# A change to a kernel

A Trainium2 kernel in raw Bass. Each change is traced through the code before it is run; then its result is given, and at the end why.

## The inputs

The reference program's inputs, by name, type and shape:

~~~text
L0_attn_x: float32 [1, 2048, 512]
L0_attn_w_qkv: float32 [1536, 512]
L0_attn_b_qkv: float32 [1536]
L0_attn_w_out: float32 [512, 512]
L0_attn_b_out: float32 [512]
L0_ffn_gate_W_packed: int32 [4096, 256]
L0_ffn_gate_scales: float32 [4096, 16]
L0_ffn_up_W_packed: int32 [4096, 256]
L0_ffn_up_scales: float32 [4096, 16]
L0_ffn_down_W_packed: int32 [512, 2048]
L0_ffn_down_scales: float32 [512, 128]
~~~

## The kernel

This version passes the check below. Parts that the changes do not touch are left out, as marked.

~~~python
from contextlib import ExitStack
import concourse.bass as bass
from concourse import mybir
ALU = mybir.AluOpType
ACT = mybir.ActivationFunctionType
AX = mybir.AxisListType
F32 = mybir.dt.float32
F32R = mybir.dt.float32r
F16 = mybir.dt.float16
BF16 = mybir.dt.bfloat16
I32 = mybir.dt.int32
P = 128
TOKENS = 2048
D = 512
KT = D // P
TB = 512
# ... lines 17 to 22 left out
GATE, UP, DOWN = 0, 1, 2
FP4_BLOCK = 32
SCALE_ROWS = 8
# ... lines 26 to 33 stand in the diff
GELU_A = 0.044715
GELU_C = 0.7978845608028654
FFN_BACK = CODE * CODE * CODE * 0.25
# ... lines 37 to 39 left out
def cols(i, n):
    return slice(i * n, (i + 1) * n)
def split_products(pe, out, w_high, w_low, x_high, x_low, first, last):
    pe.matmul(out, w_high, x_high, start=first, stop=False, skip_group_check=True)
    pe.matmul(out, w_high, x_low, start=False, stop=False, skip_group_check=True)
    return pe.matmul(out, w_low, x_high, start=False, stop=last, skip_group_check=True)
QUARTERS = TB // P
def quarter(j):
    return slice(j * HD, (j + 1) * HD)
class NormConstants:
    def __init__(self, nc, ctx):
        self.averager = ctx.enter_context(nc.sbuf_tensor("averager", [P, HD], F32))
        self.eps = ctx.enter_context(nc.sbuf_tensor("eps", [P, 1], F32))
        self.spreaders = ctx.enter_context(nc.sbuf_tensor("spreaders", [P, QUARTERS, P], F32))
        self.mean = ctx.enter_context(nc.sbuf_tensor("mean", [P, P], F32))
        self.std = ctx.enter_context(nc.sbuf_tensor("std", [P, P], F32))
        self.ready = ctx.enter_context(nc.semaphore("constants_ready"))
    def fill(self, dve):
# ... lines 58 to 61 left out
        for j in range(QUARTERS):
            dve.memset(self.spreaders[j * HD:j * HD + 1, j, :], 1.0).then_inc(self.ready, 1)
    def wait(self, engine):
        engine.wait_ge(self.ready, 3 + QUARTERS)
class Norm:
    def __init__(self, nc, ctx, tag, x, x_high, x_low, centred, squares, constants, mean_bank, var_bank, x_loaded):
        def sem(name):
            return ctx.enter_context(nc.semaphore(f"{tag}_{name}"))
# ... lines 70 to 87 left out
    def quarter_sums(self, pe, bank, tile, k):
        for j in range(QUARTERS):
            last = pe.matmul(bank[quarter(j), 0:P], self.averager[:], tile[:, cols(j, P)],
                             start=(k == 0), stop=(k == KT - 1), skip_group_check=True)
        return last
    def spread(self, pe, bank, quarters):
        for j in range(QUARTERS):
            last = pe.matmul(bank[:, cols(j, P)], self.spreaders[:, j, :], quarters[:], start=True, stop=True,
                             skip_group_check=True)
        return last
    def sums(self, pe, tb):
# ... lines 99 to 102 left out
        for k in range(KT):
            last = self.quarter_sums(pe, self.mean_bank[tb % 2], self.x[:, k, cols(tb, TB)], k)
        last.then_inc(self.sums_ready, 1)
    def take_mean(self, act, tb):
# ... lines 107 to 109 left out
        act.activation(self.mean[:], self.mean_bank[tb % 2][:, 0:P], ACT.Copy).then_inc(self.mean_taken, 1)
    def spread_mean(self, pe, tb):
        pe.wait_ge(self.mean_taken, tb + 1)
        self.spread(pe, self.mean_bank[tb % 2], self.mean).then_inc(self.mean_ready, 1)
# ... lines 114 to 127 left out
    def variance(self, pe, tb):
        if tb >= 2:
            pe.wait_ge(self.normed_ready, KT * (tb - 1))
        for k in range(KT):
            pe.wait_ge(self.squares_ready, KT * tb + k + 1)
            last = self.quarter_sums(pe, self.var_bank[tb % 2], self.squares[:, k, :], k)
        last.then_inc(self.variance_ready, 1)
# ... lines 135 to 140 left out
    def invert(self, dve, tb):
        dve.wait_ge(self.std_ready, tb + 1)
        dve.reciprocal(self.std[:], self.std[:]).then_inc(self.rstd_ready, 1)
    def spread_inverse(self, pe, tb):
        pe.wait_ge(self.rstd_ready, tb + 1)
        self.spread(pe, self.var_bank[tb % 2], self.std).then_inc(self.spread_ready, 1)
    def scale(self, dve, tb):
        dve.wait_ge(self.spread_ready, tb + 1)
        for k in range(KT):
            tile = self.centred[tb % 2][:, k, :]
            dve.tensor_tensor(tile, tile, self.var_bank[tb % 2], ALU.mult).then_inc(self.normed_ready, 1)
# ... lines 152 to 156 left out
    def low(self, pool, tb):
        for k in range(KT):
            pool.wait_ge(self.high_ready, KT * tb + k + 1)
            pool.tensor_tensor(self.x_low[:, k, cols(tb, TB)], self.centred[tb % 2][:, k, :],
                               f32(self.x_high[:, k, cols(tb, TB)]), ALU.subtract).then_inc(self.low_ready, 1)
def ffn(nc, tag, x, bank, constants, packed, scales, x_in, x_out):
    with ExitStack() as ctx:
        def sb(name, shape, dtype):
            return ctx.enter_context(nc.sbuf_tensor(f"{tag}_{name}", shape, dtype))
        def sem(name):
            return ctx.enter_context(nc.semaphore(f"{tag}_{name}"))
# ... lines 168 to 173 left out
        with ExitStack() as overlaid:
            def norm_sb(name, shape):
                return overlaid.enter_context(nc.sbuf_tensor(f"{tag}_{name}", shape, F32))
# ... lines 177 to 209 left out
        block = ctx.enter_context(nc.Block())
        @block.sync
        def _(sp):
# ... lines 213 to 217 left out
            if x_in is not None:
                sp.dma_start(x[:, :, cols(0, TB)], x_in[:, :, cols(0, TB)]).then_inc(x_loaded[0], 16)
            for piece in range(NPIECE):
                load_words(0, piece)
            if x_in is not None:
                for tb in range(1, NTB):
                    sp.dma_start(x[:, :, cols(tb, TB)], x_in[:, :, cols(tb, TB)]).then_inc(x_loaded[tb], 16)
# ... lines 225 to 228 left out
            if x_out is not None:
                for tb in range(NTB):
                    for k in range(KT):
                        st = NTB * (NGROUP - 1) + tb
                        sp.wait_ge(down_free, KT * st + KT + k + 1)
                        sp.dma_start(x_out[:, k, cols(tb, TB)], x[:, k, cols(tb, TB)]).then_inc(stored, 16)
                sp.wait_ge(stored, 16 * NTB * KT)
        @block.tensor
        def _(pe):
            def gate_up_part(gg, s, tb, m, piece, first=False, norm=False):
# ... lines 239 to 243 left out
                for k in range(KT):
# ... lines 245 to 248 left out
                    last = split_products(
# ... lines 250 to 252 left out
                if piece == UP:
                    last.then_inc(gate_up_ready, 1)
# ... lines 255 to 260 left out
            def down(gg, s, tb):
# ... lines 262 to 264 left out
                for k in range(KT):
                    pe.wait_ge(down_free, 32 * gg + (16 * s + 4 * tb + k + 1))
                    for m in range(2):
                        last = split_products(
# ... lines 269 to 271 left out
                    last.then_inc(down_ready, 1)
# ... lines 273 to 321 left out
        def _(dve):
            def unpack(gg, s, piece, first=False):
# ... lines 324 to 342 left out
                dve.tensor_tensor(weight[:, q % 2, :, :], halves,
                                  word_scales[:, piece, :].unsqueeze(1).broadcast_to([P, 2, PIECE]),
                                  ALU.mult).then_inc(weight_ready, 1)
# ... lines 346 to 361 left out
            def add_down(gg, s, tb):
                for k in range(KT):
                    dve.wait_ge(down_ready, 32 * gg + (16 * s + 4 * tb + k + 1))
                    dve.scalar_tensor_tensor(out=x[:, k, cols(tb, TB)], in0=down_bank[k],
                                             scalar=FFN_BACK, in1=x[:, k, cols(tb, TB)],
                                             op0=ALU.mult, op1=ALU.add).then_inc(down_free, 1)
# ... lines 368 to 419 left out
        def _(act):
# ... lines 421 to 425 left out
            def gelu_tiles(gg, s, tb, tiles=range(2), after_down=None):
                for m in tiles:
# ... lines 428 to 436 left out
                    act.activation(inner[:, tb % 2, m, 0, :], product[m], ACT.Copy).then_inc(inner_high_ready, 1)
# ... lines 438 to 478 left out
            with act.Fori(1, NGROUP // 2 - 1) as gg:
# ... lines 480 to 483 left out
        @block.gpsimd
        def _(pool):
# ... lines 486 to 490 left out
            def gelu_tiles(gg, s, tb, tiles=range(2)):
                for m in tiles:
# ... lines 493 to 520 left out
            group(0, 1, False)
            with pool.Fori(1, NGROUP // 2 - 1) as gg:
                group(gg, 0, False)
# ... lines 524 to 556 stand in the diff
         for item in [("chunk", t)] + ([("rows", ROWS_AT[t])] if t in ROWS_AT else [])]
# ... lines 558 to 563 stand in the diff
        return ITEMS_BEFORE.index(item)
    return len(ITEMS_BEFORE) + len(ITEMS) * during + ITEMS.index(item)
def item_at(place):
# ... lines 567 to 572 left out
class Heads:
    STACK = 3 * HD
    ROWS = STACK + 2
    LOAD = 7 * 16
    def __init__(self, nc, ctx, max_bank, qk_parts, v_parts):
        def sb(name, shape, dtype):
            return ctx.enter_context(nc.sbuf_tensor(name, shape, dtype))
        def sem(name):
            return ctx.enter_context(nc.semaphore(name))
        self.queries, self.keys, self.values = [], [], []
        with ExitStack() as overlaid:
            self.norm_centred = overlaid.enter_context(nc.sbuf_tensor("qkv_centred", [P, 2, KT, TB], F32))
        self.add_slot(nc, ctx)
        self.max_bank, self.qk_parts, self.v_parts = max_bank, qk_parts, v_parts
# ... lines 587 to 592 stand in the diff
        self.key_mask = sb("key_mask", [P, P], F32)
        self.query_mask = sb("query_mask", [P, TB], F32)
        self.masked = sb("masked", [P, 2, TB], F32)
        self.token = sb("token", [P, len(DIAGONAL)], F32)
        self.key_mask_b = sb("key_mask_b", [P, P], BF16)
        with ExitStack() as overlaid:
            self.wv = overlaid.enter_context(nc.sbuf_tensor("wv", [P, KT, D], F32))
# ... lines 600 to 605 stand in the diff
        self.max_scores_ready = sem("max_scores_ready")
        self.max_taken = sem("max_taken")
        self.max_steps = sem("max_steps")
        self.max_parts_ready = sem("max_parts_ready")
        self.rows_in_bank = sem("rows_in_bank")
        self.rows_ready = sem("rows_ready")
    def add_slot(self, nc, ctx):
# ... lines 613 to 622 stand in the diff
                         self.qk_parts[part, bass.ds(h * HD, HD), :]).then_inc(self.loaded[i], 16)
# ... lines 624 to 630 stand in the diff
        if before < 0:
            return
        (kind, j), s = item_at(before)
        if kind == "chunk":
            pe.wait_ge(self.max_taken, 120 * hp + (SLOTS * s + j + 1))
        else:
            pe.wait_ge(self.rows_ready, 12 * hp + (NTB * s + RANK[j] + 1))
    def max_chunk(self, pe, hp, s, m):
# ... lines 639 to 643 left out
        width = TB if c < b else (qt % 4 + 1) * P
        out = self.max_bank[max_bank_of(s, ("chunk", m))]
        last = pe.matmul(out[:, 0:width], self.queries[i][0:self.STACK, cols(qt, P)],
                         self.keys[i][0:self.STACK, c * TB:c * TB + width], start=True, stop=True,
                         skip_group_check=True)
        last.then_inc(self.max_scores_ready, 1)
    def rows(self, pe, hp, s, b, alone=False):
        pe.wait_ge(self.max_parts_ready, 12 * hp + (4 * s + RANK[b] + 1))
        if not alone:
            self.wait_for_max_bank(pe, hp, s, ("rows", b))
        for j in range(4):
            last = pe.matmul(self.max_bank[max_bank_of(s, ("rows", b))][0:2, cols(j, P)],
                             self.max_parts[:, b % 2, j, :], self.ident_r[:],
                             start=True, stop=True, skip_group_check=True)
        last.then_inc(self.rows_in_bank, 1)
    def take_max(self, dve, hp, s, m):
        b, qt, c = CHUNKS[m]
        dve.wait_ge(self.max_scores_ready, 120 * hp + (SLOTS * s + m + 1))
        width = TB if c < b else (qt % 4 + 1) * P
        scores = self.max_bank[max_bank_of(s, ("chunk", m))][:, 0:width]
# ... lines 664 to 666 left out
        else:
            d = DIAGONAL.index(m)
            if d >= 2:
                dve.wait_ge(self.max_taken, 120 * hp + (SLOTS * s + DIAGONAL[d - 2] + 1))
            elif s >= 1:
                dve.wait_ge(self.max_taken, 120 * hp + (SLOTS * (s - 1) + DIAGONAL[d - 2] + 1))
            dve.memset(self.token[:, d:d + 1], 0.0)
            dve.tensor_tensor_reduce(out=self.masked[:, d % 2, 0:width], in0=scores, in1=self.query_mask[:, TB - width:TB],
                                     scale=1.0, scalar=MASKED, op0=ALU.add, op1=ALU.max,
                                     accum_out=chunk_max).then_inc(self.max_taken, 1)
    def split_max(self, dve, hp, s, b):
        n = 4 * s + RANK[b]
        dve.wait_ge(self.max_taken, 120 * hp + (SLOTS * s + LAST_CHUNK[b] + 1))
# ... lines 680 to 688 left out
    def store_rows(self, act, hp, s, b):
        act.wait_ge(self.rows_in_bank, 12 * hp + (4 * s + RANK[b] + 1))
        act.activation(self.queries[s % 3][self.STACK:self.ROWS, cols(b, TB)],
                       self.max_bank[max_bank_of(s, ("rows", b))][0:2, :], ACT.Copy).then_inc(self.rows_ready, 1)
# ... lines 693 to 701 left out
def project_in(nc, x, bank, constants, w_v, b_v, w_qk, b_qk, qk_parts, v_parts, heads):
    with ExitStack() as ctx:
        def sb(name, shape, dtype):
            return ctx.enter_context(nc.sbuf_tensor(name, shape, dtype))
        def sem(name):
            return ctx.enter_context(nc.semaphore(name))
        ITEM_BANKS = 4
# ... lines 709 to 736 left out
        block = ctx.enter_context(nc.Block())
        @block.sync
        def _(sp):
# ... lines 740 to 743 left out
            for tt in range(TT):
                sp.wait_ge(full_ready, tt + 1)
                sp.dma_start(v_parts[:, :, tt, :].rearrange("h p c -> p h c"),
                             f32(parts[:, tt % ITEM_BANKS, 0, :]).rearrange("p (h c) -> p h c", c=HD))\
                  .then_inc(stored[tt % ITEM_BANKS], 16)
            def store_tile(ep, s, tb):
                sp.wait_ge(part_low_ready, 8 * ep + (4 * s + tb + 1))
                sp.dma_start(
                    qk_parts[:, bass.ds(P * ep + s * D, P), cols(tb, TB)].rearrange("l e t -> e l t"),
# ... lines 753 to 756 left out
            for i in range(ITEM_BANKS):
                sp.wait_ge(stored[i], 16 * (TT + 2 * NTB) // ITEM_BANKS)
# ... lines 759 to 763 left out
            with sp.Fori(2, NTILES // 2) as ep:
# ... lines 765 to 767 left out
            for s in range(ITEM_BANKS):
                sp.wait_ge(stored[s], 16 * (TT + NTILES * NTB) // ITEM_BANKS)
        @block.tensor
        def _(pe):
            def value_items(tts):
                for tt in tts:
# ... lines 774 to 776 left out
                    for k in range(KT):
                        if token_tile == 0:
                            pe.wait_ge(n.low_ready, KT * tb + k + 1)
                        pe.matmul(bank[tt % ITEM_BANKS], x_high[:, k, cols(tt, P)], wv_high[:, k, :],
                                  start=(k == 0), stop=False)
                        pe.matmul(bank[tt % ITEM_BANKS], x_low[:, k, cols(tt, P)], wv_high[:, k, :],
                                  start=False, stop=False)
                        last = pe.matmul(bank[tt % ITEM_BANKS], x_high[:, k, cols(tt, P)], wv_low[:, k, :],
                                         start=False, stop=(k == KT - 1))
                    last.then_inc(item_ready, 1)
            n.sums(pe, 0)
            n.spread_mean(pe, 0)
            n.sums(pe, 1)
            n.spread_mean(pe, 1)
            n.variance(pe, 0)
            n.sums(pe, 2)
            n.spread_mean(pe, 2)
            n.spread_inverse(pe, 0)
            n.sums(pe, 3)
# ... lines 796 to 809 left out
            value_items(range(10, TT))
            for ep in range(NTILES // 2):
                for s in range(2):
                    pe.wait_ge(wt_low_ready, 2 * ep + (s + 1))
                    for tb in range(NTB):
                        pe.wait_ge(full_ready, 8 * ep + (TT + 4 * s + tb - ITEM_BANKS + 1))
                        for k in range(KT):
                            last = split_products(pe, bank[tb], wt_high[s][:, k, :], wt_low[s][:, k, :],
                                                  x_high[:, k, cols(tb, TB)], x_low[:, k, cols(tb, TB)],
                                                  k == 0, k == KT - 1)
                        last.then_inc(item_ready, 1)
# ... lines 821 to 827 stand in the diff
        @block.vector
        def _(dve):
# ... lines 830 to 856 left out
            value_items(range(10, TT))
# ... lines 858 to 860 left out
            dve.tensor_copy(heads.ident_r[:], heads.ident[:]).then_inc(heads.constants_ready, 1)
            dve.tensor_copy(heads.ident_b[:], heads.ident[:]).then_inc(heads.constants_ready, 1)
            dve.tensor_copy(heads.key_mask_b[:], heads.key_mask[:]).then_inc(heads.constants_ready, 1)
            for ep in range(NTILES // 2):
                for s in range(2):
                    for tb in range(NTB):
                        i = TT + 4 * s + tb
# ... lines 868 to 873 left out
                        for kind, j in head_items_after(ep, s, tb):
                            if kind == "chunk":
# ... lines 876 to 878 left out
        @block.scalar
        def _(act):
            def tile_high(ep, s):
                act.wait_ge(item_ready, 8 * ep + (TT + 4 * (s - 1)))
                act.activation(wt_high[s][:], wt[:, bass.ds(2 * ep + s, 1), :, :].rearrange("p o k c -> p (o k) c"),
                               ACT.Copy).then_inc(wt_high_ready, 1)
            def pair(ep, last_pair):
                for s in range(2):
                    if not (last_pair and s == 1):
                        tile_high(ep + s, 1 - s)
                    for tb in range(NTB):
                        i = TT + 4 * s + tb
                        act.wait_ge(full_ready, 8 * ep + (i + 1))
                        act.wait_ge(stored[tb], 32 * ep + 16 * (i // ITEM_BANKS))
                        act.activation(parts[:, tb, 0, :], full[:, tb % 2, :], ACT.Copy)\
                           .then_inc(part_high_ready, 1)
                        for kind, j in head_items_after(ep, s, tb):
                            if kind == "rows":
# ... lines 897 to 900 left out
            act.activation(wv_high[:], wv[:], ACT.Copy).then_inc(wv_high_ready, 1)
# ... lines 902 to 914 left out
            act.activation(wt_high[0][:], wt[:, 0, :, :], ACT.Copy).then_inc(wt_high_ready, 1)
            n.standard_deviation(act, 3)
            n.high(act, 3)
            for ep in range(NTILES // 2):
                pair(ep, ep == NTILES // 2 - 1)
        @block.gpsimd
        def _(pool):
            def tile_low(ep, s):
                pool.wait_ge(wt_high_ready, 2 * ep + (s + 1))
                pool.tensor_tensor(wt_low[s][:],
                                   wt[:, bass.ds(2 * ep + s, 1), :, :].rearrange("p o k c -> p (o k) c"),
                                   f32(wt_high[s][:]), ALU.subtract)\
                    .then_inc(wt_low_ready, 1)
            def pair(ep, last_pair):
# ... lines 929 to 953 left out
            with pool.Fori(0, NTILES // 2 - 1) as ep:
                pair(ep, False)
            pair(NTILES // 2 - 1, True)
HPT = P // HD
EARLY_HEADS = range(0, HEADS - HPT)
# ... lines 959 to 977 stand in the diff
            return ctx.enter_context(nc.sbuf_tensor(name, shape, dtype))
        def sem(name):
            return ctx.enter_context(nc.semaphore(name))
        self.wo_high = sb("wo_high", [P, KT, D], F32R)
        with ExitStack() as overlaid:
            self.wo = overlaid.enter_context(nc.sbuf_tensor("wo", [P, KT, D], F32))
        self.wo_low = sb("wo_low", [P, KT, D], F32R)
        self.out_bias = sb("out_bias", [P, KT], F32)
        self.inverse_all = sb("inverse_all", [P, HEADS * TOKENS // P], F32)
        with ExitStack() as overlaid:
            self.from_heads = overlaid.enter_context(nc.sbuf_tensor("from_heads", [P, UNITS, TB], F32))
        self.normed_low = sb("normed_low", [P, UNITS, TB], F32R)
        self.normed_high = sb("normed_high", [P, UNITS, TB], F32R)
        self.inverse = sb("inverse", [P, UNITS, TB], F32)
        self.last_inverse = sb("last_inverse", [P, TB], F32)
# ... lines 993 to 999 left out
        self.unit_loaded = [sem(f"unit_loaded{i}") for i in range(UNITS)]
        self.scaled = sem("scaled")
        self.last_inverse_ready = sem("last_inverse_ready")
# ... lines 1003 to 1010 left out
    def rows(self, n):
        return P - HD if STEPS[n][1] == LATE_K else P
def load_from_heads(queue, o, o_heads, n):
    b, k = STEPS[n]
    queue.dma_start(o.from_heads[0:o.rows(n), n % UNITS, :], o_heads[k * P:k * P + o.rows(n), cols(b, TB)])\
         .then_inc(o.unit_loaded[n % UNITS], 16)
def load_inverse(queue, o, inverses, n):
    b, k = STEPS[n]
    heads = o.rows(n) // HD
    queue.dma_start(o.inverse[0:o.rows(n), n % UNITS, :],
                    inverses[k * HPT:k * HPT + heads, cols(b, TB)].unsqueeze(1).broadcast_to([heads, HD, TB]))\
         .then_inc(o.unit_loaded[n % UNITS], 16)
def move_sums(queue, o, dram, heads, to_chip, moved):
    tile, per_row = o.inverse_tile(heads)
    rows = dram[heads[0]:heads[-1] + 1].rearrange("h t -> (h t)").rearrange("(a t) -> a t", t=per_row)
    queue.dma_start(tile if to_chip else rows, rows if to_chip else tile).then_inc(moved, 16)
def attention(nc, x, bank, o_heads, sums, inverses, w_out, b_out, heads, o):
    with ExitStack() as ctx:
        def sb(name, shape, dtype):
            return ctx.enter_context(nc.sbuf_tensor(name, shape, dtype))
        def sem(name):
            return ctx.enter_context(nc.semaphore(name))
# ... lines 1033 to 1065 stand in the diff
            store(HEADS - 4, 0)
            heads.load(sp, HEADS - 1, 0)
            wait_for_stores(len(EARLY_HEADS))
            move_sums(sp, o, sums, EARLY_HEADS, True, o.sums_loaded)
            for n in range(UNITS):
                load_from_heads(sp, o, o_heads, n)
            store(HEADS - 4, 1)
# ... lines 1073 to 1075 left out
            for n in range(UNITS):
                load_inverse(sp, o, inverses, n)
            store(HEADS - 4, 2)
            wait_for_stores(LAST)
            move_sums(sp, o, sums, LATE_HEADS, True, o.sums_loaded)
# ... lines 1081 to 1083 left out
            for n in range(UNITS, len(STEPS)):
                sp.wait_ge(o.tile_done, KT * (n - UNITS + 1))
                load_from_heads(sp, o, o_heads, n)
                load_inverse(sp, o, inverses, n)
        @block.tensor
        def _(pe):
# ... lines 1090 to 1101 stand in the diff
                width = (b + 1) * TB - q0
                last = pe.matmul(score_bank_of(s, u)[:, 0:width], keys[i][0:ROWS, cols(kt, P)],
                                 queries[i][0:ROWS, q0:q0 + width], start=True, stop=(kt < 4 * b),
                                 skip_group_check=True)
                if kt < 4 * b:
                    last.then_inc(scores_ready, 1)
            def masks(s, u):
# ... lines 1109 to 1130 stand in the diff
                    of, u = divmod(t + AHEAD, SLOTS)
                    scores(hp, s + of, u)
                    masks_of(s + of, u, False)
                    heads.max_chunk(pe, hp, s + 1, t)
                    if t in ROWS_AT:
# ... lines 1136 to 1143 stand in the diff
                first = g == 0 and n == 0 or g > 0 and n == LAST_OF_GROUP[g - 1] + 1
                pe.wait_ge(o.scaled_low, n + 1)
                if n == 0:
                    pe.wait_ge(o.wo_low_ready, 1)
                    pe.wait_ge(heads.max_taken, SLOTS * HEADS)
                    pe.wait_ge(heads.rows_ready, NTB * HEADS)
                for f in range(KT):
                    if first and g >= 1 and g != 6:
                        pe.wait_ge(o.x_updated, KT * (5 if g == 7 else g - 1) + f + 1)
                    split_products(pe, bank[f if g == 6 else 4 + f], o.wo_high[:, k, cols(f, P)],
                                   o.wo_low[:, k, cols(f, P)], o.normed_high[:, n % UNITS, :],
                                   o.normed_low[:, n % UNITS, :], first, n == LAST_OF_GROUP[g])\
                        .then_inc(o.tile_done, 1)
            def last_head(hp):
                for t in range(SLOTS):
                    u = t + AHEAD
                    if u < SLOTS:
                        scores(hp, 0, u)
                        masks_of(0, u, False)
                    if t in ROWS_AT and ROWS_AT[t] in OWN_ROWS:
                        heads.rows(pe, hp, 0, ROWS_AT[t], alone=True)
                    if u < SLOTS:
                        masks_of(0, u, True)
# ... lines 1167 to 1180 stand in the diff
            last_head(HEADS // 3)
        @block.vector
        def _(dve):
            def head(hp, s):
                for m in range(SLOTS):
                    heads.take_max(dve, hp, s + 1, m)
                    if m == LAST_CHUNK[CHUNKS[m][0]]:
                        heads.split_max(dve, hp, s + 1, CHUNKS[m][0])
            heads.fill_ones(dve, 2)
            def scale(n):
# ... lines 1191 to 1207 stand in the diff
                if g == 0:
                    dve.wait_ge(o.bias_loaded, 16)
                for f in range(KT):
                    dve.wait_ge(o.tile_done, KT * n + f + 1)
                    tile = x[:, f, cols(b, TB)]
                    product = bank[f if g == 6 else 4 + f]
                    if k == LATE_K:
                        dve.tensor_tensor(tile, product, tile, ALU.add).then_inc(o.x_updated, 1)
                    else:
                        dve.scalar_tensor_tensor(out=tile, in0=product, scalar=o.out_bias[:, f:f + 1], in1=tile,
                                                 op0=ALU.add, op1=ALU.add).then_inc(o.x_updated, 1)
            def invert(hs, moved):
# ... lines 1220 to 1226 stand in the diff
            head(HEADS // 3 - 1, 1)
            invert(EARLY_HEADS, 1)
            head(HEADS // 3 - 1, 2)
            for n in range(6):
                scale(n)
            invert(LATE_HEADS, 2)
            scale(6)
            scale(7)
# ... lines 1235 to 1246 stand in the diff
            scale(14)
            scale(15)
            update(4)
            last_head_out(1)
            last_head_out(0)
            update(5)
            update(6)
            update(7)
# ... lines 1255 to 1275 stand in the diff
                    exps(hp, s + of, u)
                    if t in ROWS_AT:
                        heads.store_rows(act, hp, s + (ROWS_AT[t] not in OWN_ROWS), ROWS_AT[t])
                    if t % BATCH == BATCH - 1:
                        take_outs(hp, s, t)
            def high(n):
                act.wait_ge(o.scaled, scaled_at(n))
                act.activation(o.normed_high[:, n % UNITS, :], o.from_heads[:, n % UNITS, :], ACT.Copy)\
                   .then_inc(o.scaled_high, 1)
            def last_head(hp):
                for t in range(SLOTS):
                    if t + AHEAD < SLOTS:
                        exps(hp, 0, t + AHEAD)
                    if t in ROWS_AT and ROWS_AT[t] in OWN_ROWS:
                        heads.store_rows(act, hp, 0, ROWS_AT[t])
# ... lines 1291 to 1297 stand in the diff
                exps(0, 0, u)
            with act.Fori(0, HEADS // 3) as hp:
                for s in range(3):
                    head(hp, s)
            act.wait_ge(o.wo_loaded, 16)
            act.activation(o.wo_high[:], o.wo[:], ACT.Copy).then_inc(o.wo_high_ready, 1)
# ... lines 1304 to 1312 stand in the diff
                pool.wait_ge(o.scaled_high, n + 1)
                pool.tensor_tensor(o.normed_low[:, n % UNITS, :], o.from_heads[:, n % UNITS, :],
                                   f32(o.normed_high[:, n % UNITS, :]), ALU.subtract).then_inc(o.scaled_low, 1)
def attend(nc, x, bank, constants, w_v, b_v, w_qk, b_qk, w_out, b_out, qk_parts, v_parts, o_heads, sums, inverses):
    with ExitStack() as ctx:
        heads = Heads(nc, ctx, bank[4:8], qk_parts, v_parts)
        project_in(nc, x, bank, constants, w_v, b_v, w_qk, b_qk, qk_parts, v_parts, heads)
        o = OutProjection(nc, ctx)
        attention(nc, x, bank, o_heads, sums, inverses, w_out, b_out, heads, o)
def build(nc, x_in, packed, scales, w_v, b_v, w_qk, b_qk, w_out, b_out, out):
    def scratch(name, shape):
        return nc.dram_tensor(name, shape, F32, kind="Internal").ap()
    qk_parts = scratch("qk_parts", (2, 2 * D, TOKENS))
    v_parts = scratch("v_parts", (HEADS, P, TT, HD))
    o_heads = scratch("o_heads", (D, TOKENS))
    sums = scratch("sums", (HEADS, TOKENS))
    inverses = scratch("inverses", (HEADS, TOKENS))
    with ExitStack() as ctx:
        x = ctx.enter_context(nc.sbuf_tensor("x", [P, KT, TOKENS], F32))
        psum = ctx.enter_context(nc.psum_tensor("psum", [P, 8, TB], F32))
        bank = [psum[:, i, :] for i in range(8)]
        constants = NormConstants(nc, ctx)
        ffn(nc, "ffn1", x, bank, constants, packed, scales, x_in, None)
        attend(nc, x, bank, constants, w_v, b_v, w_qk, b_qk, w_out, b_out, qk_parts, v_parts, o_heads, sums, inverses)
# ... lines 1337 to 1372 left out
def kernel(**inputs):
# ... lines 1374 to 1378 left out
    args = [nc.dram_tensor(name, a.shape, mybir.dt.from_np(a.dtype), kind="ExternalInput").ap()
            for name, a in arrays.items()]
    out = nc.dram_tensor("out", (P, KT, TOKENS), F32, kind="ExternalOutput").ap()
# ... lines 1382 to 1385 left out
~~~

## The check

Each version is built for the chip and then run in the instruction-level simulator with its race detector on. The run must end, and the outputs must be finite and agree with the reference within bounds. A version can fail by a data race, a semaphore race, a deadlock, NaN or inf, wrong values, a read of memory that it has not written, or a refusal by the build. The simulator fills memory that was never written with NaN and refuses most reads of bytes that still belong to an earlier tile.

## Change 1, to the kernel above

~~~diff
--- before.py
+++ after.py
@@ -26,8 +26,6 @@
 HEADS = 16
 HD = D // HEADS
 TT = TOKENS // P
-VCOLS = HD + 1
-LANE = 64
 SM_SCALE = 1.0 / float(HD) ** 0.5
 EPS = 1e-5
 CODE = 2.0 ** 14
@@ -524,33 +522,21 @@
                 group(gg, 1, False)
             group(NGROUP // 2 - 1, 0, False)
             group(NGROUP // 2 - 1, 1, True)
-def tiles_of_block(b):
-    diagonal = [4 * b + 3 - j for j in range(4)]
-    if b < 2:
-        return list(range(4 * b + 4))
-    spread = [kt for j in range(4) for kt in (2 * j, 2 * j + 1, diagonal[j])]
-    return spread + list(range(8, 4 * b))
-LANES = [[(b, kt) for b in lane for kt in tiles_of_block(b)] for lane in ((3, 0), (2, 1))]
-TILES = [tile for pair in zip(*LANES) for tile in pair]
 BLOCKS = (3, 2, 1, 0)
+TILES = [(b, kt) for b in BLOCKS for kt in range(4 * b + 4)]
 RANK = {b: BLOCKS.index(b) for b in BLOCKS}
 CHUNKS = [(b, qt, c) for b in BLOCKS for qt in range(4 * b, 4 * b + 4) for c in range(b + 1)]
 SLOTS = len(TILES)
 FIRST_OF_BLOCK = [[tile[0] for tile in TILES].index(b) for b in BLOCKS]
-LAST_OF_BLOCK = [max(t for t in range(SLOTS) if TILES[t][0] == b) for b in BLOCKS]
 LAST_CHUNK = {b: max(m for m in range(SLOTS) if CHUNKS[m][0] == b) for b in BLOCKS}
-LANE_OF = {b: lane for lane in range(2) for b, _ in LANES[lane]}
-OUTS = [(2,), (3,), (1, 0)]
-OUT_DONE = [max(t for t in range(SLOTS) if TILES[t][0] in blocks) for blocks in OUTS]
-OUTS_BEFORE = {3: 0, 2: 0, 1: 1, 0: 2}
+OUT_DONE = [max(t for t in range(SLOTS) if TILES[t][0] == b) for b in BLOCKS]
+NOUT = len(BLOCKS)
 SCORE_BANKS = 3
 BATCH = 4
 AHEAD = BATCH
-RING = 2 * BATCH
+RING = 3 * BATCH
 DIAGONAL_TILES = [t for t in range(SLOTS) if TILES[t][1] >= 4 * TILES[t][0]]
-ORDER = [t for j in range(0, SLOTS, BATCH)
-         for t in sorted(range(j, j + BATCH), key=lambda t: (t in DIAGONAL_TILES, t not in DIAGONAL_TILES and t % 2, t))]
-FIRST_SCORE = [u for u in range(SLOTS) if TILES[ORDER[u]][0] not in [TILES[t][0] for t in ORDER[:u]]]
+BATCHES = SLOTS // BATCH
 ROWS_AT = {3: 0, 19: 3, 31: 2, 39: 1}
 OWN_ROWS = (0,)
 ITEMS = [item for t in range(SLOTS)
@@ -558,6 +544,18 @@
 ITEMS_BEFORE = [item for item in ITEMS if item[0] == "chunk" or item[1] not in OWN_ROWS]
 MAX_BANKS = 4
 DIAGONAL = [m for m in range(SLOTS) if CHUNKS[m][2] == CHUNKS[m][0]]
+def rows_of_values(q):
+    return quarter(QUARTERS - 1 - q)
+def rows_of_sums(q, last_head):
+    return rows_of_values(q) if last_head else quarter(q)
+def diagonal_rounds():
+    for r in range(BATCH + 1):
+        for lane in range(QUARTERS):
+            q = QUARTERS - 1 - lane
+            if r <= q:
+                yield "values", q, r
+            else:
+                yield "sums", lane, r - q - 1
 def place_of(s, item):
     during = s if item[0] == "rows" and item[1] in OWN_ROWS else s - 1
     if during < 0:
@@ -587,6 +585,7 @@
         self.chunk_max = sb("chunk_max", [P, 2, 4, NTB], F32)
         self.minus_max = sb("minus_max", [P, 2, 4], F32)
         self.max_parts = sb("max_parts", [P, 2, 4, 2], F32R)
+        self.ones = sb("ones", [P, HD], F32)
         self.ident = sb("ident", [P, P], F32)
         self.ident_r = sb("ident_r", [P, P], F32R)
         self.ident_b = sb("ident_b", [P, P], BF16)
@@ -600,6 +599,7 @@
             self.wv_high = overlaid.enter_context(nc.sbuf_tensor("wv_high", [P, KT, D], F32R))
             self.wv_low = overlaid.enter_context(nc.sbuf_tensor("wv_low", [P, KT, D], F32R))
         self.add_slot(nc, ctx)
+        self.left_free = sb("left_free", [P, TB], F32)
         self.filled = sem("filled")
         self.constants_ready = sem("heads_constants_ready")
         self.loaded = [sem(f"head_loaded{i}") for i in range(3)]
@@ -613,10 +613,11 @@
         i = len(self.queries)
         self.queries.append(ctx.enter_context(nc.sbuf_tensor(f"queries{i}", [self.ROWS, TOKENS], F32R)))
         self.keys.append(ctx.enter_context(nc.sbuf_tensor(f"keys{i}", [self.ROWS, TOKENS], F32R)))
-        self.values.append(ctx.enter_context(nc.sbuf_tensor(f"values{i}", [P, TT, LANE], F32)))
+        self.values.append(ctx.enter_context(nc.sbuf_tensor(f"values{i}", [P, TT, HD], F32)))
     def fill_ones(self, engine, i):
         engine.memset(f32(self.keys[i][self.STACK:self.ROWS, :]), 1.0).then_inc(self.constants_ready, 1)
-        engine.memset(self.values[i][:, :, HD:LANE], 1.0).then_inc(self.constants_ready, 1)
+        if i == 0:
+            engine.memset(self.ones[:], 1.0).then_inc(self.constants_ready, 1)
     def load(self, sp, h, i):
         for part, row in ((0, 0), (1, HD), (0, 2 * HD)):
             sp.dma_start(f32(self.queries[i][row:row + HD, :]),
@@ -624,7 +625,7 @@
         for part, row in ((0, 0), (0, HD), (1, 2 * HD)):
             sp.dma_start(f32(self.keys[i][row:row + HD, :]),
                          self.qk_parts[part, bass.ds(h * HD + D, HD), :]).then_inc(self.loaded[i], 16)
-        sp.dma_start(self.values[i][:, :, 0:HD],
+        sp.dma_start(self.values[i][:],
                      self.v_parts[bass.ds(h, 1)].rearrange("o p t c -> (o p) t c")).then_inc(self.loaded[i], 16)
     def wait_for_max_bank(self, pe, hp, s, item):
         before = place_of(s, item) - MAX_BANKS
@@ -821,7 +822,7 @@
                         for kind, j in head_items_after(ep, s, tb):
                             if kind == "chunk":
                                 if j == 0:
-                                    pe.wait_ge(heads.constants_ready, 7)
+                                    pe.wait_ge(heads.constants_ready, 6)
                                 heads.max_chunk(pe, 0, 0, j)
                             else:
                                 heads.rows(pe, 0, 0, j)
@@ -959,19 +960,19 @@
 LATE_HEADS = range(HEADS - HPT, HEADS - 1)
 LAST = HEADS - 1
 LATE_K = KT - 1
-STEPS = [(b, k) for b in (2, 3, 1) for k in range(LATE_K)] + [(2, LATE_K), (3, LATE_K)]
+STEPS = [(b, k) for b in (3, 2, 1) for k in range(LATE_K)] + [(3, LATE_K), (2, LATE_K)]
 STEPS += [(0, k) for k in range(LATE_K)] + [(1, LATE_K), (0, LATE_K)]
 STEPS_AT = {1: [0], 2: [1], 3: [2], 4: [3], 5: [4], 6: [5], 7: [6, 7], 8: [8, 9], 9: [10]}
 BEHIND = range(11, len(STEPS))
 UNITS = 8
 LAST_OF_GROUP = [2, 5, 8, 9, 10, 13, 14, 15]
-LAST_HEAD_OUT = (2, 3, 1, 0)
-SCALED = [0, 1, 2, 3, 4, 5, 6, 7, 8, 9, "block 2", 10, 11, 12, "block 3", 13, 14, 15, "block 1", "block 0"]
+LAST_HEAD_OUT = (3, 2, 1, 0)
+SCALED = [0, 1, 2, 3, 4, 5, 6, 7, 8, 9, "block 3", 10, 11, 12, "block 2", 13, 14, 15, "block 1", "block 0"]
 def group_of(n):
     return min(g for g in range(len(LAST_OF_GROUP)) if n <= LAST_OF_GROUP[g])
 def scaled_at(n):
     b, k = STEPS[n]
-    return SCALED.index(f"block {b}" if k == LATE_K else n) + 1
+    return QUARTERS * (SCALED.index(f"block {b}" if k == LATE_K else n) + 1)
 class OutProjection:
     def __init__(self, nc, ctx):
         def sb(name, shape, dtype):
@@ -1033,33 +1034,33 @@
         heads.add_slot(nc, ctx)
         ROWS, queries, keys, values = heads.ROWS, heads.queries, heads.keys, heads.values
         probs = sb("probs", [P, RING, TB], F32)
-        heads_out = sb("heads_out", [P, 2, TB], F32)
-        start = sb("start", [P, 4], F32)
+        heads_out = sb("heads_out", [P, NOUT, 2, P], F32)
+        start = sb("start", [P, 7], F32)
         score_bank, out_bank = bank[0:SCORE_BANKS], bank[SCORE_BANKS]
         scores_ready = sem("scores_ready")
         probs_ready = sem("probs_ready")
         out_ready = sem("out_ready")
         out_free = sem("out_free")
-        out_stored = [sem(f"out_stored{e}") for e in range(len(OUTS))]
+        out_stored = [sem(f"out_stored{e}") for e in range(NOUT)]
         block = ctx.enter_context(nc.Block())
         @block.sync
         def _(sp):
-            def store(h0, s, outs=range(len(OUTS))):
-                for e in outs:
-                    sp.wait_ge(out_free, 3 * h0 + (3 * s + e + 1 + 3))
-                    for b in OUTS[e]:
-                        row = LANE_OF[b] * LANE
-                        sp.dma_start(o_heads[bass.ds(h0 * HD + s * HD, HD), cols(b, TB)],
-                                     heads_out[row:row + HD, e // 2, :]).then_inc(out_stored[e], 16)
-                        sp.dma_start(sums[bass.ds(h0 + s, 1), cols(b, TB)],
-                                     heads_out[row + HD:row + VCOLS, e // 2, :]).then_inc(out_stored[e], 16)
+            def store(h0, s):
+                for e in range(NOUT):
+                    b = BLOCKS[e]
+                    sp.wait_ge(out_free, NOUT * h0 + (NOUT * s + e + 1 + 1))
+                    for q in range(QUARTERS):
+                        sp.dma_start(o_heads[bass.ds(h0 * HD + s * HD, HD), b * TB + q * P:b * TB + (q + 1) * P],
+                                     heads_out[rows_of_values(q), e, 0, :]).then_inc(out_stored[e], 16)
+                    sp.dma_start(sums[bass.ds(h0 + s, 1), cols(b, TB)].rearrange("o (q t) -> (o q) t", q=QUARTERS),
+                                 heads_out[0:P:HD, e, 1, :]).then_inc(out_stored[e], 16)
             def wait_for_stores(heads_stored):
-                for e in range(len(OUTS)):
-                    sp.wait_ge(out_stored[e], 32 * len(OUTS[e]) * (heads_stored + 1))
+                for e in range(NOUT):
+                    sp.wait_ge(out_stored[e], 80 * (heads_stored + 1))
             heads.load(sp, 2, 2)
             sp.dma_start(o.wo[:], w_out).then_inc(o.wo_loaded, 16)
             sp.dma_start(o.out_bias[:], b_out).then_inc(o.bias_loaded, 16)
-            with sp.Fori(0, HEADS // 3 - 1) as hp:
+            for hp in range(HEADS // 3 - 1):
                 for s in range(3):
                     store(3 * hp, s)
                     heads.load(sp, 3 * hp + (s + 3), s)
@@ -1090,12 +1091,12 @@
             def score_bank_of(s, u):
                 return score_bank[(SLOTS * s + u) % SCORE_BANKS]
             def scores(hp, s, u, first=False):
-                b, kt = TILES[ORDER[u]]
+                b, kt = TILES[u]
                 i = s % 3
-                if u in FIRST_SCORE:
+                if u in FIRST_OF_BLOCK:
                     pe.wait_ge(heads.rows_ready, 12 * hp + (4 * s + RANK[b] + 1))
                     if s == 2 and u == 0:
-                        pe.wait_ge(heads.constants_ready, 9)
+                        pe.wait_ge(heads.constants_ready, 7)
                 if not (first and u < SCORE_BANKS):
                     pe.wait_ge(probs_ready, 120 * hp + (SLOTS * s + u - SCORE_BANKS + 1))
                 q0 = max(b * TB, kt * P)
@@ -1109,22 +1110,37 @@
                 for v in (u - 1, u):
                     pe.matmul(score_bank_of(s, v)[:, 0:P], heads.ident_b[:], heads.key_mask_b[:],
                               start=False, stop=True, skip_group_check=True).then_inc(scores_ready, 1)
-            def with_values(hp, s, t, columns=VCOLS):
+            def value_lane(s, t, q):
                 b, kt = TILES[t]
-                i = s % 3
-                if t in FIRST_OF_BLOCK:
-                    pe.wait_ge(out_free, 9 * hp + (3 * s + OUTS_BEFORE[b] + 3))
-                if t % BATCH == 0:
-                    pe.wait_ge(probs_ready, 120 * hp + (SLOTS * s + t + BATCH))
-                off = max(0, kt * P - b * TB)
-                row = t % 2 * LANE
-                last = pe.matmul(out_bank[row:row + columns, off:TB], values[i][:, kt, 0:columns],
-                                 probs[:, (SLOTS * s + t) % RING, 0:TB - off], start=(t in FIRST_OF_BLOCK),
-                                 stop=(t in LAST_OF_BLOCK), skip_group_check=True)
-                if t in OUT_DONE:
+                col = (q - max(0, kt - 4 * b)) * P
+                return pe.matmul(out_bank[rows_of_values(q), 0:P], values[s % 3][:, kt, :],
+                                 probs[:, (SLOTS * s + t) % RING, col:col + P], start=(t in FIRST_OF_BLOCK),
+                                 stop=(t in OUT_DONE), skip_group_check=True)
+            def sum_lane(tile, q, j, last_head=False):
+                col = (q - j) * P
+                return pe.matmul(out_bank[rows_of_sums(q, last_head), P:2 * P], heads.ones[:],
+                                 tile[:, col:col + P], start=False, stop=False, skip_group_check=True)
+            def meet_batch(hp, s, i, last_head=False):
+                t0 = BATCH * i
+                tiles = [probs[:, (SLOTS * s + t0 + j) % RING, :] for j in range(BATCH)]
+                if t0 in FIRST_OF_BLOCK:
+                    pe.wait_ge(out_free, 3 * NOUT * hp + (NOUT * s + FIRST_OF_BLOCK.index(t0) + 1))
+                pe.wait_ge(probs_ready, 120 * hp + (SLOTS * s + t0 + BATCH))
+                diagonal = t0 in DIAGONAL_TILES
+                if diagonal and not last_head:
+                    for kind, q, j in diagonal_rounds():
+                        last = value_lane(s, t0 + j, q) if kind == "values" else sum_lane(tiles[j], q, j)
+                else:
+                    for j in range(BATCH):
+                        for q in range(j if diagonal else 0, QUARTERS):
+                            last = value_lane(s, t0 + j, q)
+                    for j in range(BATCH):
+                        for q in range(j if diagonal else 0, QUARTERS):
+                            last = sum_lane(tiles[j], q, j if diagonal else 0, last_head)
+                if t0 + BATCH - 1 in OUT_DONE:
                     last.then_inc(out_ready, 1)
             def masks_of(s, u, in_batch):
-                if ORDER[u] in DIAGONAL_TILES and ORDER[u] % 2 == 1 and (u % BATCH == BATCH - 1) == in_batch:
+                if u in DIAGONAL_TILES and u % 2 == 1 and (u % BATCH == BATCH - 1) == in_batch:
                     masks(s, u)
             def head(hp, s):
                 for t in range(SLOTS):
@@ -1136,8 +1152,7 @@
                         heads.rows(pe, hp, s + (ROWS_AT[t] not in OWN_ROWS), ROWS_AT[t])
                     masks_of(s + of, u, True)
                     if t % BATCH == BATCH - 1:
-                        for v in range(t + 1 - BATCH, t + 1):
-                            with_values(hp, s, v)
+                        meet_batch(hp, s, t // BATCH)
             def project(n):
                 k = STEPS[n][1]
                 g = group_of(n)
@@ -1167,14 +1182,11 @@
                     if t % BATCH == BATCH - 1:
                         for n in STEPS_AT.get(t // BATCH, []):
                             project(n)
-                        for v in range(t + 1 - BATCH, t + 1):
-                            with_values(hp, 0, v, columns=LANE)
+                        meet_batch(hp, 0, t // BATCH, last_head=True)
                 for n in BEHIND:
                     project(n)
             for u in range(AHEAD):
                 scores(0, 0, u, first=True)
-                if ORDER[u] in DIAGONAL_TILES and ORDER[u] % 2 == 1:
-                    masks(0, u)
             with pe.Fori(0, HEADS // 3) as hp:
                 for s in range(3):
                     head(hp, s)
@@ -1191,17 +1203,17 @@
                 unit = n % UNITS
                 dve.wait_ge(o.unit_loaded[unit], 32 * (n // UNITS + 1))
                 tile = o.from_heads[0:o.rows(n), unit, :]
-                dve.tensor_tensor(tile, tile, o.inverse[0:o.rows(n), unit, :], ALU.mult).then_inc(o.scaled, 1)
+                dve.tensor_tensor(tile, tile, o.inverse[0:o.rows(n), unit, :], ALU.mult).then_inc(o.scaled, QUARTERS)
             def last_head_out(b):
-                e = [b in blocks for blocks in OUTS].index(True)
+                e = RANK[b]
                 n = STEPS.index((b, LATE_K))
-                row = LANE_OF[b] * LANE
-                dve.wait_ge(out_free, 3 * LAST + e + 1 + 3)
-                dve.reciprocal(o.last_inverse[row:row + HD, :], heads_out[row + HD:row + LANE, e // 2, :])\
-                   .then_inc(o.last_inverse_ready, 1)
+                dve.wait_ge(out_free, NOUT * LAST + e + 1 + 1)
+                dve.reciprocal(o.last_inverse[:, cols(e, P)], heads_out[:, e, 1, :]).then_inc(o.last_inverse_ready, 1)
                 dve.wait_ge(o.last_inverse_ready, LAST_HEAD_OUT.index(b) + 1)
-                dve.tensor_tensor(o.from_heads[P - HD:P, n % UNITS, :], heads_out[row:row + HD, e // 2, :],
-                                  o.last_inverse[row:row + HD, :], ALU.mult).then_inc(o.scaled, 1)
+                for q in range(QUARTERS):
+                    dve.tensor_tensor(o.from_heads[P - HD:P, n % UNITS, cols(q, P)],
+                                      heads_out[rows_of_values(q), e, 0, :],
+                                      o.last_inverse[rows_of_values(q), cols(e, P)], ALU.mult).then_inc(o.scaled, 1)
             def update(g):
                 n = LAST_OF_GROUP[g]
                 b, k = STEPS[n]
@@ -1220,7 +1232,7 @@
                 tile, _ = o.inverse_tile(hs)
                 dve.wait_ge(o.sums_loaded, 16 * moved)
                 dve.reciprocal(tile, tile).then_inc(o.inverse_ready, 1)
-            with dve.Fori(0, HEADS // 3 - 1) as hp:
+            for hp in range(HEADS // 3 - 1):
                 for s in range(3):
                     head(hp, s)
             head(HEADS // 3 - 1, 0)
@@ -1235,12 +1247,12 @@
             update(0)
             scale(8)
             scale(9)
-            last_head_out(2)
+            last_head_out(3)
             update(1)
             scale(10)
             scale(11)
             scale(12)
-            last_head_out(3)
+            last_head_out(2)
             scale(13)
             update(2)
             update(3)
@@ -1255,21 +1267,19 @@
         @block.scalar
         def _(act):
             def exps(hp, s, u):
-                t = ORDER[u]
-                b, kt = TILES[t]
+                b, kt = TILES[u]
                 width = TB - max(0, kt * P - b * TB)
                 act.wait_ge(scores_ready, 120 * hp + (SLOTS * s + u + 1))
-                act.activation(probs[:, (SLOTS * s + t) % RING, 0:width], score_bank[(SLOTS * s + u) % SCORE_BANKS][:, 0:width],
+                act.activation(probs[:, (SLOTS * s + u) % RING, 0:width],
+                               score_bank[(SLOTS * s + u) % SCORE_BANKS][:, 0:width],
                                ACT.Exp, scale=SM_SCALE).then_inc(probs_ready, 1)
-            def take_out(hp, s, e, columns=VCOLS):
-                act.wait_ge(out_ready, 9 * hp + (3 * s + e + 1))
-                act.wait_ge(out_stored[e], 96 * len(OUTS[e]) * hp + 32 * len(OUTS[e]) * (s + 1))
-                rows = slice(min(LANE_OF[b] for b in OUTS[e]) * LANE, max(LANE_OF[b] for b in OUTS[e]) * LANE + columns)
-                act.activation(heads_out[rows, e // 2, :], out_bank[rows, :], ACT.Copy).then_inc(out_free, 1)
-            def take_outs(hp, s, t, columns=VCOLS):
-                for e in range(len(OUTS)):
-                    if t - BATCH < OUT_DONE[e] <= t:
-                        take_out(hp, s, e, columns)
+            def take_out(hp, s, e):
+                act.wait_ge(out_ready, 3 * NOUT * hp + (NOUT * s + e + 1))
+                act.wait_ge(out_stored[e], 240 * hp + 80 * (s + 1))
+                act.activation(heads_out[:, e, :, :], out_bank[:, 0:2 * P], ACT.Copy).then_inc(out_free, 1)
+            def take_outs(hp, s, t):
+                if t in OUT_DONE:
+                    take_out(hp, s, OUT_DONE.index(t))
             def head(hp, s):
                 for t in range(SLOTS):
                     of, u = divmod(t + AHEAD, SLOTS)
@@ -1291,7 +1301,7 @@
                     if t % BATCH == BATCH - 1:
                         for n in STEPS_AT.get(t // BATCH + 1, BEHIND[:3]):
                             high(n)
-                        take_outs(hp, 0, t, columns=LANE)
+                        take_outs(hp, 0, t)
                 for n in BEHIND[3:]:
                     high(n)
             for u in range(AHEAD):
@@ -1304,9 +1314,9 @@
             last_head(HEADS // 3)
         @block.gpsimd
         def _(pool):
-            pool.memset(start[:, 0:1], 0.0).then_inc(out_free, 3)
-            for e in range(len(OUTS)):
-                pool.memset(start[:, e + 1:e + 2], 0.0).then_inc(out_stored[e], 32 * len(OUTS[e]))
+            pool.memset(start[:, 0:1], 0.0).then_inc(out_free, 1)
+            for e in range(NOUT):
+                pool.memset(start[:, e + 1:e + 2], 0.0).then_inc(out_stored[e], 80)
             pool.wait_ge(o.wo_high_ready, 1)
             pool.tensor_tensor(o.wo_low[:], o.wo[:], f32(o.wo_high[:]), ALU.subtract).then_inc(o.wo_low_ready, 1)
             for n in range(len(STEPS)):
~~~

### Trace

1. The diff in order.
 - Constants: `VCOLS` and `LANE` go. `TILES` becomes block order 3,2,1,0, `OUT_DONE` has one entry per block, `NOUT=4`, `RING` goes 8 to 12, and `ORDER` goes.
 - `diagonal_rounds` and the row maps are new.
 - `Heads`: new `ones` and `left_free`, values become `[P,TT,32]`, `constants_ready` totals become 6 and 7.
 - Steps and scaling: blocks 3 and 2 swap, `scaled` counts in fours.
 - Attention: `heads_out` is `[P,4,2,128]`, `out_stored` has four semaphores at 80 per head, `out_free` starts at 1.
 - SP and DVE loops are unrolled in Python.
 - PE: `meet_batch` puts values in columns 0:128 and sums in 128:256 of bank 3.
 - ACT: `exps` in tile order, `take_out` copies 256 columns. Pool sets the starting counts.

2. Tile numbers. Blocks own t=0..15, 16..27, 28..35, 36..39. `FIRST_OF_BLOCK`=[0,16,28,36] and `OUT_DONE`=[15,27,35,39]. Diagonal tiles are 12..15, 24..27, 32..35, 36..39, each exactly one batch of 4. `t0 in DIAGONAL_TILES` therefore describes the whole batch.

3. Who writes `ones`? `fill_ones(.,0)` does, with its own increment. Three DVE copies, two increments for slot 0 and one for slot 1 make 6, and slot 2 makes 7. The calls for slots 0 and 1 are left out, but the old total of 7 equals 3+2+2. PE waits for 6 before its first head chunk, so `ones` is written before any sum.

4. Overlays. `norm_centred` is 16384 B; slot 0 is 8192+8192+2048=18432 B, which still covers it. Slot 1 shrank from 20480 to 18432 B, and `left_free` adds 2048 B. Later buffers therefore start at the same 20480 B from the start of `wv`. No buffer moves further over `wv_low`.

5. Space. Attention changes by 8192 (probs) −6144 (values) +2048+128+12 = +4236 B. The printed buffers come to roughly 199 thousand bytes, against the about 208 KiB (212992) that the Trainium skill's SBUF page gives as usable. Some lines are left out, but the printed sum leaves over 13 KB.

6. Could sums add onto stale PSUM data? `value_lane` has `start=(t in FIRST_OF_BLOCK)`. For t0=0, j=0 runs q=0..3, touching quadrants 3,2,1,0, before any sum. By the PSUM page a start clears the whole bank for the quadrant written, so each later sum with `start=False` overwrites at first and then adds. No second start falls within the block.

7. Block 0 is both first and diagonal. Quadrant 0 (`lane=0`, q=3) runs values j=0..3, then sum q=0,j=0. Quadrant 3 (q=0) runs value j=0, then sums q=3,j=0..3. Quadrants 1 and 2 run values 0..2 and 0..1, then sums 0..1 and 0..2. Round 0 is a starting value everywhere. Each q gets j=0..q for both kinds, and `col=(q-j)*128` matches the shortened probability tile. Stop is absent on several quadrants, but `last_mm` has no effect and `skip_group_check=True` is set.

8. Ring. 120 % 12 = 0, so slots stay consistent across Fori trips. `exps(u)` overwrites u−12. `scores(u)` is issued at t=u−4, after that older batch ended no later than u−9. PE matmuls complete in program order, and ACT waits `scores_ready`. The reuse is ordered.

9. Masks. u=13 is masked before `max_chunk`, u=15 after it. The only rows item alongside a diagonal in-batch mask is t=31 (u=35). `rows` there waits for bank item chunk 28 and max parts of block 2 (last chunk 27), both DVE work already fed. The first four scores have kt=0..3 of block 3 and need no mask, so the removed lines cost nothing.

10. `out_free`. Pool gives 1. Head 0 block index 0 waits 1, index 1 waits 2, index 3 waits 4; head 1 index 0 waits 5. SP waits `4*h+e+2`, and DVE on head 15 waits 62..65. Each matches the ACT count.

11. `out_stored`. Four value DMAs and one sums DMA give 80. ACT for head n waits 80(n+1), the Pool's 80 plus n heads; head 15 waits 1280. `wait_for_stores(12)` is 1040, already observed by ACT before head 12 writes its output. Fewer increments cannot stand in for a missing store.

12. Store layout. Sums for q sit in quadrant q, and `heads_out[0:P:HD,e,1,:]` takes partitions 0,32,64,96 in that order. Values for q are in quadrant 3−q, and the DMA uses the same map. The destination merges a size-1 dimension, `(o q)`, whose stride is not contiguous with q. A size-1 stride addresses nothing; the builder's treatment is not shown.

13. ACT copy: output `[128,2,128]`, input `[128,256]`. The element counts agree and both are dense, so the data lands rightly. Whether the builder demands equal dimensions is not shown, so a small doubt remains.

14. Last head. Sums use `rows_of_values(q)`, so the reciprocal lies on the same partitions as the values, and both `tensor_tensor` inputs start in one quadrant. DVE waits `last_inverse_ready` 1..4 in the order 3,2,1,0.

15. `scaled`. Step 9 waits 4*11=44 and step 10 waits 60. ACT does high(9) at t=31 and needs the block 3 output from t=15; high(10) at t=35 needs block 2 from t=27. DVE before that needs project(5), at batch 6. Scale(13) needs project(5) too. No cycle appears.

16. Bank 3 reuse: `project(14)` has g=6 and writes bank 3. Can it meet ACT's last `take_out`? high(14) waits 76, which includes block 1 (`out_free` 64), not block 0's 65. But ACT issues `take_out(e=3)` at t=39 before `BEHIND[3:]`, and high(14) is in that tail. ACT is strict FIFO by the skill, and the chain goes `scaled_high`, Pool, `scaled_low`, PE. The read precedes the write by ACT's order, although the former direct `out_free` chain is gone. The detector's treatment of it leaves some doubt.

17. Unrolling SP and DVE leaves the counts alone: hp=0..3 yields the same expressions as integers.

18. Counts, lanes, ring and overlays agree. The riskiest new access is `project(14)` on bank 3, closed by ACT issuing `take_out` ahead of `for n in BEHIND[3:]: high(n)`. The shape forms in steps 12 and 13 leave a minor chance of refusal. The forecast is a pass.

Verdict before the run: it passes the check (chance of passing: 72 in 100).

### Result

The version passed the check. It also gave the right result on a Trainium2 chip.

## Why change 1 passed

A near version failed with a data race:

~~~text
PsumBankConflict: PSUM bank conflict (core 0): Activation READ(psum) and the earlier PE WRITE(psum) both use PSUM bank 3, partitions 0-31, and nothing orders them: the earlier instruction is PE instruction #11764 and engine Activation is only synchronized with PE instructions through #11748.
Prior Instruction I-8698 :  PE Matmult out=[dt.float32@psum_set+1792:[[4096, 32], [1, 128]]] in=[dt.float32@probs_set+384:[[6144, 128], [1, 128]], dt.float32@values0_set:[[512, 128], [1, 32]]] start_tensor_calc=True stop_tensor_calc=False tile_size=(128, 32) tile_position=(0, 0) 
[cut]
~~~

From that version to this one (the hunks that bear on the fault; 3 others are left out):

~~~diff
--- before.py
+++ after.py
@@ -557,6 +557,4 @@
             else:
                 yield "sums", lane, r - q - 1
-def out_columns(b):
-    return cols(RANK[b] % 2, 2 * P)
 def place_of(s, item):
     during = s if item[0] == "rows" and item[1] in OWN_ROWS else s - 1
@@ -1116,22 +1114,21 @@
                 b, kt = TILES[t]
                 col = (q - max(0, kt - 4 * b)) * P
-                return pe.matmul(out_bank[rows_of_values(q), out_columns(b)][:, 0:P], values[s % 3][:, kt, :],
+                return pe.matmul(out_bank[rows_of_values(q), 0:P], values[s % 3][:, kt, :],
                                  probs[:, (SLOTS * s + t) % RING, col:col + P], start=(t in FIRST_OF_BLOCK),
                                  stop=(t in OUT_DONE), skip_group_check=True)
-            def sum_lane(b, tile, q, j, last_head=False):
+            def sum_lane(tile, q, j, last_head=False):
                 col = (q - j) * P
-                return pe.matmul(out_bank[rows_of_sums(q, last_head), out_columns(b)][:, P:2 * P], heads.ones[:],
+                return pe.matmul(out_bank[rows_of_sums(q, last_head), P:2 * P], heads.ones[:],
                                  tile[:, col:col + P], start=False, stop=False, skip_group_check=True)
             def meet_batch(hp, s, i, last_head=False):
                 t0 = BATCH * i
-                b = TILES[t0][0]
                 tiles = [probs[:, (SLOTS * s + t0 + j) % RING, :] for j in range(BATCH)]
                 if t0 in FIRST_OF_BLOCK:
-                    pe.wait_ge(out_free, 3 * NOUT * hp + (NOUT * s + RANK[b] + 1))
+                    pe.wait_ge(out_free, 3 * NOUT * hp + (NOUT * s + FIRST_OF_BLOCK.index(t0) + 1))
                 pe.wait_ge(probs_ready, 120 * hp + (SLOTS * s + t0 + BATCH))
                 diagonal = t0 in DIAGONAL_TILES
                 if diagonal and not last_head:
                     for kind, q, j in diagonal_rounds():
-                        last = value_lane(s, t0 + j, q) if kind == "values" else sum_lane(b, tiles[j], q, j)
+                        last = value_lane(s, t0 + j, q) if kind == "values" else sum_lane(tiles[j], q, j)
                 else:
                     for j in range(BATCH):
@@ -1280,5 +1277,5 @@
                 act.wait_ge(out_ready, 3 * NOUT * hp + (NOUT * s + e + 1))
                 act.wait_ge(out_stored[e], 240 * hp + 80 * (s + 1))
-                act.activation(heads_out[:, e, :, :], out_bank[:, out_columns(BLOCKS[e])], ACT.Copy).then_inc(out_free, 1)
+                act.activation(heads_out[:, e, :, :], out_bank[:, 0:2 * P], ACT.Copy).then_inc(out_free, 1)
             def take_outs(hp, s, t):
                 if t in OUT_DONE:
@@ -1318,5 +1315,5 @@
         @block.gpsimd
         def _(pool):
-            pool.memset(start[:, 0:1], 0.0).then_inc(out_free, 2)
+            pool.memset(start[:, 0:1], 0.0).then_inc(out_free, 1)
             for e in range(NOUT):
                 pool.memset(start[:, e + 1:e + 2], 0.0).then_inc(out_stored[e], 80)
~~~

All four output blocks accumulate in `out_bank`, PSUM bank 3, and ACT drains that bank with `take_out`. The easiest break is PE starting the next block while ACT still reads the last one. The rule, in the message and in the Trainium skill's PSUM page, is that PE and ACT must be ordered per bank and 32-partition quadrant; different columns do not help.

This version starts `out_free` at 1. For head 0, block 0 (t=36) waits for `NOUT * s + FIRST_OF_BLOCK.index(t0) + 1` = 4, so three `take_out` copies have finished.

The near version alternated column halves through `out_columns` and started `out_free` at 2. In the last head the same wait, `3 * NOUT * 5 + 4` = 64, passes after two of that head's copies, with block 1's copy possibly still running. The message fits: `psum_set+1792` is 3*512+256, bank 3 column 256, an odd-rank block. `probs_set+384` is ring slot 0, column 384, and `values0` gives s=0. With `start_tensor_calc=True` that is t=36 (36 % 12 = 0), q=3, partitions 0-31. The ACT read is likely block 1's `take_out` on columns 0:256; the message does not name it. The columns are disjoint, yet bank and quadrant are shared.

The trace in hindsight. The forecast was right. Step 10 came closest: its counts 2, 4 and 5, and by the same expression 64 for block 0 of the last head, are waits that make the block follow the previous copy. It checked them as arithmetic and never stated that PE writes and ACT reads share bank 3 between blocks, so the main risk was closed without being named. Step 16 did apply that bank rule, to `project(14)`.

The sums 4236 B, 1040, 1280, 44, 60 and 76 recount correctly.

The result settles the doubts on the `(o q)` view in step 12, the copy shapes in step 13 and the detector's view of the order in step 16. Step 3 rested on left-out `fill_ones` calls, and step 5 on a total with lines missing.

To carry over. When a change lets accumulation blocks take turns in one PSUM bank, work out from the semaphore's starting count how many drains have finished before each block's first matmul. Treat separate columns in the same bank and quadrant as a conflict unless the previous drain is ordered first.
